# A change to a kernel

A Trainium2 kernel in raw Bass. Each change is traced through the code before it is run; then its result is given, and at the end why.

## The inputs

From the reference program:

~~~python
kernel_name = 'mk_early_fusion_embed_d1_tok_img512_r4_3cd7f2'
~~~

The reference program's inputs, by name, type and shape:

~~~text
x: float32 [8, 3, 224, 224]
x_txt: int32 [8, 512]
L0_tok_w: float32 [128, 768]
L0_tok_b: float32 [128]
L0_txt_w: float32 [50257, 128]
L0_attn_Wqkv: float32 [128, 384]
L0_attn_Wpos: float32 [128, 128]
L0_attn_u_bias: float32 [8, 16]
L0_attn_v_bias: float32 [8, 16]
L0_attn_Wproj: float32 [128, 128]
L0_attn_bproj: float32 [128]
L0_ffn_fc1_w: float32 [512, 128]
L0_ffn_fc1_b: float32 [512]
L0_ffn_fc2_w: float32 [64, 512]
L0_ffn_fc2_b: float32 [64]
~~~

## The kernel

This version passes the check below. Parts that the changes do not touch are left out, as marked.

~~~python
from contextlib import ExitStack
import concourse.bass as bass
from concourse import mybir
F32 = mybir.dt.float32
BF16 = mybir.dt.bfloat16
I32 = mybir.dt.int32
ALU = mybir.AluOpType
ACT = mybir.ActivationFunctionType
AXIS_X = mybir.AxisListType.X
BATCH = 8
CH = 128
HEADS = 8
DH = CH // HEADS
IMG = 196
TXT = 512
SEQ = IMG + TXT
TILES = 6
TP = SEQ // TILES
HALF = SEQ // 2
KP = 6
HID = 512
LOW = CH // 2
EPS = 1e-5
SCALE = DH**-0.5
GROUP = 4
ROWS = 120
STEPS = 6
SLOTS = 6
# ... lines 29 to 34 stand in the diff
    return min(ROWS, SEQ - t * ROWS)
class Tally:
    def __init__(self, sem, per, before=0):
        self.sem, self.per, self.before, self.n = sem, per, before, 0
    def start(self, it):
        self.base, self.n = it * self.per + self.before, 0
    def inc(self, instruction):
        instruction.then_inc(self.sem, 1)
# ... lines 43 to 46 left out
def alone(eng):
    eng.nop(nofuse=True)
def tiles3(ap, width):
    return ap[:, :, 0:3 * width].rearrange("p a (b c) -> p a b c", b=3)
def spread(ap, n):
    return ap.unsqueeze(2).broadcast_to([ap.shape[0], ap.shape[1], n])
def spread_to(ap, shape, axis):
    return ap.unsqueeze(axis).broadcast_to(shape)
SIDE = {"emb": 1, "emb_turn": 2, "norm_turn": 2, "proj": 4, "v": 2, "heads": 3, "back": 2, "out": 2,
        "low": 1, "fc1": 4, "fc2": 1}
# ... lines 57 to 66 stand in the diff
THIRDS_B = UNITS * THIRDS_U
LAG = 2
PV_FROM = 2
COLS = 2 * ROWS
PAIR = 2
# ... lines 72 to 77 stand in the diff
AT_OUT = (17, 18)
AT_V = (20, 21)
AT_EMB = 22
AT_EMB_TURN = (24, 25)
AT_LOW = 28
# ... lines 83 to 92 stand in the diff
def count(b, per, n):
    value = b * per + n
    return None if isinstance(value, int) and value <= 0 else value
def exists(b, n=0, per=1):
# ... lines 97 to 105 stand in the diff
        def sb(name, shape, dt=F32):
            return ctx.enter_context(nc.sbuf_tensor("s_" + name, shape, dt))
        def psum(name, shape, dt=F32):
            return ctx.enter_context(nc.psum_tensor(name, shape, dt))
# ... lines 110 to 118 stand in the diff
        shifted = [sb(f"shifted{i}", [ROWS, GROUP, SEQ]) for i in range(SHIFT_RING)]
        top = sb("top", [ROWS, GROUP])
        probs_t = [sb(f"probs_t{i}", [128, GROUP, TILES, COLS]) for i in range(2)]
# ... lines 122 to 128 stand in the diff
        fc2_t = sb("fc2_t", [128, CHUNKS, LOW])
        fc2_b = sb("fc2_b", [TP, LOW])
        w_up = sb("w_up", [LOW, HID])
        minus_half = sb("minus_half", [TP, TILES])
        early = probs_t[1][:].rearrange("p h j n -> p (h j n)")
        pe_t = early[:, 0:SEQ]
# ... lines 135 to 144 stand in the diff
        normed_t = sb("normed_t", [CH, SEQ])
        heads_all = sb("heads", [128, TILES, CH])
# ... lines 147 to 153 stand in the diff
        inv = sb("inv", [TP, 4 * GROUP])
        fin_total, fin_mean, fin_var, fin_rstd = (sb(f"fin_{x}", [TP, TILES]) for x in
                                                  ("total", "mean", "var", "rstd"))
# ... lines 157 to 163 left out
        ps_pos = psum("ps_pos", [128, 2, 512])
        ps_key = psum("ps_key", [128, 2, 512])
        ps_turn = psum("ps_turn", [128, 2, 512])
        ps_out = psum("ps_out", [128, 512])
# ... lines 168 to 183 stand in the diff
        pos_read = sem("pos_read")
        key_scored = sem("key_scored")
        summed = sem("summed")
        lowered = sem("lowered")
        turned = sem("turned")
        expd = sem("expd")
        weighed = sem("weighed")
        out_read = sem("out_read")
        filled = {job: sem(f"filled_{job}") for job in SIDE}
        emptied = {job: sem(f"emptied_{job}") for job in SIDE}
# ... lines 194 to 199 stand in the diff
        third_part = sem("third_part")
        v_spread = sem("v_spread")
        biased, fin_step, fin_centered, fin_squared, fin_var_ok, fin_rstd_ok, fin_normed = (sem(x) for x in (
            "biased", "fin_step", "fin_centered", "fin_squared", "fin_var_ok", "fin_rstd_ok", "fin_normed"))
        var_step = sem("var_step")
        low_ok, both_ok, activated, result_ok = (sem(x) for x in (
            "low_ok", "both_ok", "activated", "result_ok"))
        def reached(job, b, i=0):
            return count(b, SIDE[job], i + 1)
# ... lines 209 to 236 stand in the diff
                for half in range(2):
                    w = 2 * k + half
                    sp.wait_ge(pos_read, count(b, SLOTS_B, PAIR * (w + 1)))
                    alone(sp)
                    sp.dma_start(rows[:, PAIR * half:PAIR * (half + 1)], raw[w % RAW_RING][0:rows_of(t)]
                                 ).then_inc(raw_stored[w % RAW_RING], 16)
            def load_shifted(b, k):
                g, t = k // STEPS % UNITS, k % STEPS
                if (used := count(b, SLOTS_B, GROUP * (k - SHIFT_RING + 1))) is not None:
                    sp.wait_ge(turned, used)
                alone(sp)
                last = 2 * (k + (1 if t < STEPS - 1 else 0)) + 1
                for w in range(last - RAW_RING + 1, last + 1):
                    sp.wait_ge(raw_stored[w % RAW_RING], count(b, 16 * PAIRS_B // RAW_RING, 16 * (w // RAW_RING + 1)))
                    alone(sp)
                rows = dram["raw"][g, :, SEQ:SEQ * (SEQ + 1)].rearrange("h (n m) -> n h m", m=SEQ)
# ... lines 253 to 271 stand in the diff
                load_shifted(0, k)
            def batch(b):
                for k in range(STEPS_B):
                    if exists(b, (k + SHIFT_RING - 1) // STEPS, UNITS):
# ... lines 276 to 289 stand in the diff
            batch(BATCH - 2)
            batch(BATCH - 1)
        @block.gpsimd
        def _(pool):
            def gather(b):
                if (used := reached("emb", b - 1)) is not None:
                    pool.wait_ge(filled["emb"], used)
                alone(pool)
                pool.dma_start(patches[:], io["patches"][b]).then_inc(patches_in, 16)
                if (used := count(b, 16 * TILES, 0)) is not None:
                    pool.wait_ge(gathered, used)
# ... lines 301 to 307 stand in the diff
                    pool.indirect_dma_start(
# ... lines 309 to 326 stand in the diff
                    pool.wait_ge(weighed, used)
                alone(pool)
# ... lines 329 to 341 stand in the diff
                alone(pool)
                pool.dma_start(out[b].rearrange("(p j) c -> p j c", j=TILES), fin_h[:]
                               ).then_inc(result_stored, 16)
                pool.wait_ge(result_stored, count(b, 16, 16))
# ... lines 346 to 349 left out
            pool.memset(minus_half[:], -0.5).then_inc(presets, 1)
            gather(0)
            for i in range(RAW_RING):
# ... lines 353 to 387 stand in the diff
                if before:
                    store_result(b - 1)
            batch(0)
            with pool.Fori(1, BATCH - 2) as b:
# ... lines 392 to 398 stand in the diff
        @block.tensor
        def _(pe):
            side = {"emptied": None}
            def fill(job, b, i=0):
                if side["emptied"] is not None:
                    pe.wait_ge(*side["emptied"])
                side["emptied"] = (emptied[job], reached(job, b, i))
            def embed(b):
                fill("emb", b)
                pe.wait_ge(patches_in, count(b, 16, 16))
                for c in range(KP):
                    last = pe.matmul(ps_side[:, 0:IMG], tok_w[:, c, :], patches[:, c, :],
                                     start=(c == 0), stop=(c == KP - 1))
                last.then_inc(filled["emb"], 1)
            def turn_embedding(b, a):
                fill("emb_turn", b, a)
                pe.wait_ge(emptied["emb"], reached("emb", b))
                alone(pe)
                for i in range(3):
                    j = 3 * a + i
                    n = (IMG - j + TILES - 1) // TILES
                    last = pe.transpose(three(CH)[0:n, i, :], emb_t[:, j:IMG:TILES], ident[:])
                last.then_inc(filled["emb_turn"], 1)
            def turn_normed(b, a):
                fill("norm_turn", b, a)
                pe.wait_ge(normed_ok, count(b, 1, 1))
                for i in range(3):
                    last = pe.transpose(three(TP)[:, i, :], normed[:, 3 * a + i, :], ident[0:TP, 0:TP])
                last.then_inc(filled["norm_turn"], 1)
# ... lines 428 to 454 left out
            def project_out(b, a):
                fill("out", b, a)
                pe.wait_ge(emptied["back"], reached("back", b, 1))
                for i in range(3):
                    last = pe.matmul(three(CH)[0:TP, i, :], heads_n[:, 3 * a + i, :], w_proj[:],
                                     start=True, stop=True)
                last.then_inc(filled["out"], 1)
            def turn_low(b):
# ... lines 463 to 465 left out
                for s in range(LOWS):
                    last = pe.transpose(ps_side[0:LOW, s * TP:(s + 1) * TP], low[:, s, :], ident[0:TP, 0:TP])
# ... lines 468 to 473 left out
            def narrow(b, s):
# ... lines 475 to 477 left out
                for c in range(CHUNKS):
                    last = pe.matmul(ps_side[0:TP, s * LOW:(s + 1) * LOW], hidden[:, c, s * TP:(s + 1) * TP],
                                     fc2_t[:, c, :], start=(c == 0), stop=(c == CHUNKS - 1))
                if s == LOWS - 1:
# ... lines 482 to 506 stand in the diff
                t, hh = n // GROUP % STEPS, n % GROUP
                rows = rows_of(t)
                pe.wait_ge(lowered, count(b, SLOTS_B, n + 1))
                if (used := count(b, SLOTS_B, n)) is not None:
                    pe.wait_ge(expd, used)
                for j in range(TILES):
                    last = pe.transpose(tiles3(ps_turn, ROWS)[0:TP, j // 3, j % 3, 0:rows],
# ... lines 514 to 516 left out
            def weigh(b, m, j):
# ... lines 518 to 524 left out
                for hh in range(GROUP):
                    last = pe.matmul(ps_out[hh * VW:(hh + 1) * VW, 0:cols_], v_ones[u % UNITS][:, j, hh, :],
# ... lines 527 to 559 left out
            def batch(b):
                for n in range(SLOTS_B):
                    if exists(b, n // SLOTS_U + 1, UNITS):
                        score_positions(b, n + SLOTS_U)
# ... lines 564 to 588 stand in the diff
                if n in (1, 3):
                    turn_embedding(1, n // 2)
                if n in (20, 21):
# ... lines 592 to 615 left out
        def _(act):
            def bias_embedding(b):
                act.wait_ge(filled["emb"], reached("emb", b))
                if (used := reached("emb_turn", b - 1, 1)) is not None:
                    act.wait_ge(filled["emb_turn"], used)
                act.activation(emb_t[:], ps_side[:, 0:IMG], ACT.Identity,
# ... lines 622 to 632 stand in the diff
                    act.wait_ge(filled["proj"], used)
                if (used := count(b, 2, 0)) is not None:
                    act.wait_ge(filled["v"], used)
                act.activation(normed_t[:].rearrange("c (p a b) -> c a b p", a=2, b=3)[:, a], three(TP),
                               ACT.Copy).then_inc(emptied["norm_turn"], 1)
            def take_projection(b, i):
                act.wait_ge(filled["proj"], reached("proj", b, i))
                if i == 0:
                    act.wait_ge(filled["norm_turn"], reached("norm_turn", b, 1))
                m, a = i // 2, i % 2
# ... lines 643 to 659 stand in the diff
                    act.wait_ge(v_spread, used)
                act.activation(v_rows[:, 3 * a:3 * a + 3, :], three(CH)[0:TP], ACT.Copy
                               ).then_inc(emptied["v"], 1)
            def take_back(b, a):
                act.wait_ge(filled["back"], reached("back", b, a))
                act.activation(heads_n[:, 3 * a:3 * a + 3, :], three(TP), ACT.Copy).then_inc(emptied["back"], 1)
# ... lines 666 to 672 stand in the diff
                act.activation(low_t[:], ps_side[0:LOW, 0:LOWS * TP], ACT.Copy).then_inc(emptied["low"], 1)
            def gelu(b):
                act.wait_ge(emptied["fc1"], reached("fc1", b, 3))
                act.activation(hidden[:], hidden[:], ACT.Gelu).then_inc(activated, 1)
            def read_positions(b, n):
                w, t, hh = n // PAIR, n // GROUP % STEPS, n % PAIR
# ... lines 679 to 682 left out
                rows = rows_of(t)
                act.activation(raw[w % RAW_RING][0:rows, hh, 1:SEQ + 1].rearrange("p (a n) -> p a n", a=2),
                               ps_pos[0:rows, :, 0:HALF], ACT.Copy).then_inc(pos_read, 1)
            def exponentials(b, n):
                m, t, hh = n // THIRD, n // GROUP % STEPS, n % GROUP
                rows = rows_of(t)
# ... lines 689 to 692 left out
                at = t % 2 * ROWS
# ... lines 694 to 733 left out
            def batch(b):
                for n in range(SLOTS_B):
                    if exists(b, n // SLOTS_U + 1, UNITS):
# ... lines 737 to 765 stand in the diff
                    square(1)
                if n in (20, 21):
# ... lines 768 to 782 left out
        def _(dve):
            means = Tally(mean_step, 2)
            fin = Tally(fin_step, 8)
            def place_embedding(b, a):
                dve.wait_ge(gathered, count(b, 16 * TILES, 16 * TILES))
                dve.wait_ge(filled["emb_turn"], reached("emb_turn", b, a))
                whole = IMG // TILES
                if a == 0:
                    last = dve.tensor_copy(h[0:whole + 1, 0:3, :], three(CH)[0:whole + 1])
                else:
                    dve.tensor_copy(h[0:whole, 3:6, :], three(CH)[0:whole])
                    rest_tiles = IMG % TILES - 3
                    last = dve.tensor_copy(h[whole:whole + 1, 3:3 + rest_tiles, :],
                                           three(CH)[whole:whole + 1, 0:rest_tiles])
                last.then_inc(emptied["emb_turn"], 1)
            def means_of(b):
                means.start(b)
                dve.wait_ge(emptied["emb_turn"], reached("emb_turn", b, 1))
                m = means.inc(dve.reduce_sum(total[:], h[:], AXIS_X))
                dve.wait_ge(mean_step, m)
                means.inc(dve.tensor_scalar(mean[:], total[:], 1.0 / CH, None, ALU.mult))
# ... lines 804 to 838 stand in the diff
                dve.wait_ge(fin_step, m)
                dve.tensor_tensor(heads[:, 2 * c:2 * c + 2, :].rearrange("p j (x d) -> p (j x) d", d=DH),
                                  src[:, :, 0:DH], spread(inv[:], DH), ALU.mult).then_inc(emptied["heads"], 1)
            def add_projection(b, a):
                dve.wait_ge(biased, count(b, 1, 1))
                dve.wait_ge(filled["out"], reached("out", b, a))
                dve.tensor_tensor(fin_h[:, 3 * a:3 * a + 3, :], fin_h[:, 3 * a:3 * a + 3, :],
                                  three(CH)[0:TP], ALU.add).then_inc(emptied["out"], 1)
# ... lines 847 to 942 left out
                    result(b - 1)
            def batch(b):
# ... lines 945 to 967 stand in the diff
            batch(BATCH - 2)
            batch(BATCH - 1)
# ... lines 970 to 986 left out
    return np.stack([np.sin(ang), np.cos(ang)], axis=-1).reshape(SEQ, CH).T
def interpolation(np):
    pos = np.linspace(0.0, 1.0, CH, dtype=np.float32) * np.float32(LOW - 1)
    i0 = np.clip(np.floor(pos).astype(np.int32), 0, LOW - 2)
    w = pos - i0.astype(np.float32)
    m = np.zeros((CH, LOW), np.float32)
# ... lines 993 to 998 stand in the diff
    from concourse.bass_utils import run_bass_kernel_spmd
    x = np.asarray(inputs["x"])
# ... lines 1001 to 1005 left out
    arrays = {
        "patches": patches,
        "index": index.reshape(BATCH, TP, TILES),
        "table": np.asarray(inputs["L0_txt_w"]),
        "tok_w": np.asarray(inputs["L0_tok_w"]).T.reshape(KP, 128, CH).transpose(1, 0, 2),
# ... lines 1011 to 1018 stand in the diff
        "interp_t": interpolation(np),
        "fc1_t": np.asarray(inputs["L0_ffn_fc1_w"]).T,
# ... lines 1021 to 1026 left out
    io = {name: nc.dram_tensor(name, a.shape, mybir.dt.from_np(a.dtype), kind="ExternalInput").ap()
# ... lines 1028 to 1031 left out
~~~

## The check

Each version is built for the chip and then run in the instruction-level simulator with its race detector on. The run must end, and the outputs must be finite and agree with the reference within bounds. A version can fail by a data race, a semaphore race, a deadlock, NaN or inf, wrong values, a read of memory that it has not written, or a refusal by the build. The simulator fills memory that was never written with NaN and refuses most reads of bytes that still belong to an earlier tile. The race detector takes semaphore waits and drains, with what follows from them, as order. Queue order serves between TensorE's matmuls and transposes, except in the row-tile case below; on another engine it does not order a compute instruction's write after an earlier compute instruction's read, whatever the distance. It also counts as data races, when nothing orders them, two engines on one PSUM bank and 32-partition quadrant, reads included; two matmuls from different row tiles of one tiling mode into one bank and quadrant; and two Pool instructions in which different Q7 cores both read or both write the same 16 partitions, the cores being counted from each operand's start partition. A wait on an engine's compute instruction covers its earlier compute instructions. Most reads of SBUF or PSUM bytes last written under another tensor's name are refused, padding included.

## Change 1, to the kernel above

~~~diff
--- before.py
+++ after.py
@@ -29,6 +29,7 @@
 Q_PARTS = (0, 0, 0, 1, 1, 2)
 K_PARTS = (0, 1, 2, 0, 1, 0)
 PACKED = SLOTS * DH
+EXTRA = 3
 VW = 32
 UNITS = HEADS // GROUP
 def rows_of(t):
@@ -57,10 +58,11 @@
 HALF_TILES = TILES // 2
 CHUNKS = HID // 128
 LOWS = TILES // 2
-SPLITS = (0, 1, 2)
-SPLIT_QV, SPLIT_QU, SPLIT_K = SPLITS
+SPLITS = (0, 1)
+SPLIT_Q, SPLIT_K = SPLITS
 SLOTS_U = STEPS * GROUP
 SLOTS_B = UNITS * SLOTS_U
+HALF_Q = STEPS // 2 * ROWS
 STEPS_B = UNITS * STEPS
 THIRD = 2 * GROUP
 THIRDS_U = SLOTS_U // THIRD
@@ -72,6 +74,7 @@
 RAW_RING = 3
 PAIRS_B = SLOTS_B // PAIR
 SHIFT_RING = 3
+PRESETS = 1 + RAW_RING + 2 * UNITS
 AT_PROJ = (0, 1, 2, 3)
 AT_HEADS = (10, 11, 12)
 AT_BACK = (14, 15)
@@ -83,10 +86,10 @@
 AT_FC1 = (29, 30, 31, 32)
 AT_FC2 = (36, 37, 38)
 AT_NORM_TURN = (40, 41)
-AT_FIRST = (2, 5, 8)
-AT_REST = (3, 6, 9)
-AT_SECOND = (4, 7, 10)
-AT_LAST = (5, 8, 11)
+AT_FIRST = (2, 5)
+AT_REST = (3, 6)
+AT_SECOND = (4, 7)
+AT_LAST = (5, 8)
 AT_FIN_MEAN, AT_FIN_CENTER, AT_FIN_SQUARE, AT_FIN_VAR, AT_FIN_NORM, AT_FIN_LOW = 19, 20, 22, 23, 25, 26
 AT_GELU = 34
 AT_MEAN, AT_CENTER, AT_SQUARE, AT_VAR, AT_NORM = 27, 29, 30, 31, 34
@@ -97,9 +100,9 @@
     return not isinstance(b, int) or 0 <= b * per + n < BATCH * per
 def layer(nc, io, out):
     dram = {name: nc.dram_tensor("scratch_" + name, shape, dt, kind="Internal").ap() for name, shape, dt in (
-        ("h", (BATCH, TP, TILES * CH), F32),
-        ("qk", (BATCH, 3, 3, CH, SEQ), BF16),
+        ("qk", (BATCH, 2, 3, CH, SEQ), BF16),
         ("pos", (3, CH, SEQ), BF16),
+        ("bias", (3, HEADS, SEQ), BF16),
         ("raw", (UNITS, GROUP, SEQ * (SEQ + 1)), F32),
     )}
     with ExitStack() as ctx:
@@ -110,9 +113,8 @@
         def sem(name):
             return ctx.enter_context(nc.semaphore(name))
         ident = sb("ident", [128, 128])
-        pos_pack = sb("pos_pack", [PACKED, HEADS, SEQ], BF16)
-        qv_pack = [sb(f"qv_pack{g}", [PACKED, GROUP, SEQ], BF16) for g in range(UNITS)]
-        qu_pack = [sb(f"qu_pack{g}", [PACKED, GROUP, SEQ], BF16) for g in range(UNITS)]
+        pos_pack = sb("pos_pack", [PACKED + EXTRA, HEADS, SEQ], BF16)
+        q_pack = [sb(f"q_pack{g}", [PACKED + EXTRA, GROUP, SEQ], BF16) for g in range(UNITS)]
         k_pack = [sb(f"k_pack{g}", [PACKED, GROUP, SEQ], BF16) for g in range(UNITS)]
         v_ones = [sb(f"v_ones{g}", [TP, TILES, GROUP, VW]) for g in range(UNITS)]
         raw = [sb(f"raw{i}", [ROWS, PAIR, SEQ + 1]) for i in range(RAW_RING)]
@@ -122,7 +124,7 @@
         out_t = [sb(f"out_t{g}", [128, SEQ]) for g in range(UNITS)]
         tok_w = sb("tok_w", [128, KP, CH])
         w_qkv = sb("w_qkv", [CH, 3 * CH])
-        cols = sb("cols", [CH, 3])
+        cols = sb("cols", [CH, 2])
         w_proj = sb("w_proj", [CH, CH])
         b_proj = sb("b_proj", [TP, CH])
         fc1_b = sb("fc1_b", [128, CHUNKS])
@@ -135,10 +137,16 @@
         w_pos = early[:, 720:720 + CH]
         fc1_t = early[:, 1024:1024 + HID]
         interp_t = early[:, 1536:1536 + LOW]
+        u_heads = early[:, 1600:1600 + HEADS]
+        v_heads = early[:, 1608:1608 + HEADS]
+        v_less_u = early[:, 1616:1616 + HEADS]
+        bias_x = early[0:HEADS, 1632:1632 + SEQ]
+        bias_rest = early[0:HEADS, 2352:2352 + SEQ]
+        bias_parts = sb("bias_parts", [HEADS, 3, SEQ], BF16)
         patches = sb("patches", [128, KP, IMG])
         index = sb("index", [TP, TILES], I32)
         emb_t = sb("emb_t", [CH, IMG])
-        h = sb("h", [TP, TILES, CH])
+        h, h_next, h_now = (sb(name, [TP, TILES, CH]) for name in ("h", "h_next", "h_now"))
         total, mean, var, rstd = (sb(f"{x}", [TP, TILES]) for x in ("total", "mean", "var", "rstd"))
         normed_all = sb("normed", [128, TILES, CH])
         normed = normed_all[0:TP]
@@ -147,7 +155,10 @@
         heads = heads_all[0:TP]
         q_x = normed_all[:].rearrange("p j c -> p (j c)")[:, 0:SEQ]
         k_x = heads_all[:].rearrange("p j c -> p (j c)")[:, 0:SEQ]
-        rest = sb("rest", [CH, SEQ])
+        scratch = sb("scratch", [128, TILES, CH])
+        rest = scratch[:].rearrange("p j c -> p (j c)")[:, 0:SEQ]
+        squares = scratch[0:TP]
+        pos_rest = early[:, 3072:3072 + SEQ]
         parts = [sb(f"parts{i}", [CH, 3, SEQ], BF16) for i in range(2)]
         v_rows = sb("v_rows", [TP, TILES, CH])
         fin_h = sb("fin_h", [TP, TILES, CH])
@@ -168,16 +179,14 @@
         ps_side = psum("ps_side", [128, 512])
         def three(width):
             return ps_side[:, 0:3 * width].rearrange("p (b c) -> p b c", b=3)
-        consts_in = sem("consts_in")
+        consts_in, finish_consts_in = sem("consts_in"), sem("finish_consts_in")
         pos_in = sem("pos_in")
         presets = sem("presets")
-        patches_in, index_in, gathered, fin_h_in = (sem(x) for x in (
-            "patches_in", "index_in", "gathered", "fin_h_in"))
-        qv_in = [sem(f"qv_in{g}") for g in range(UNITS)]
-        qu_in = [sem(f"qu_in{g}") for g in range(UNITS)]
+        patches_in, index_in, gathered = (sem(x) for x in ("patches_in", "index_in", "gathered"))
+        q_in = [[sem(f"q_in{g}_{half}") for half in range(2)] for g in range(UNITS)]
         k_in = [sem(f"k_in{g}") for g in range(UNITS)]
         shifted_in = [sem(f"shifted_in{i}") for i in range(SHIFT_RING)]
-        pos_stored, h_stored, result_stored = (sem(x) for x in ("pos_stored", "h_stored", "result_stored"))
+        pos_stored, result_stored = sem("pos_stored"), sem("result_stored")
         parts_stored = [sem(f"parts_stored{i}") for i in range(2)]
         raw_stored = [sem(f"raw_stored{i}") for i in range(RAW_RING)]
         pos_scored = sem("pos_scored")
@@ -194,6 +203,9 @@
         pos_projected, up_done, up_ok = (sem(x) for x in ("pos_projected", "up_done", "up_ok"))
         mean_step, centered_ok, squared, var_ok, rstd_ok, normed_ok = (sem(x) for x in (
             "mean_step", "centered_ok", "squared", "var_ok", "rstd_ok", "normed_ok"))
+        h_kept, h_moved = sem("h_kept"), sem("h_moved")
+        bias_made, bias_step, bias_parted = sem("bias_made"), sem("bias_step"), sem("bias_parted")
+        no_bias = sem("no_bias")
         first_part = sem("first_part")
         rest_ok = sem("rest_ok")
         second_part = sem("second_part")
@@ -209,28 +221,27 @@
         block = ctx.enter_context(nc.Block())
         @block.sync
         def _(sp):
-            def load_pack(dst, src, parts_of, g, arrived):
+            def load_pack(dst, src, parts_of, g, at, arrived):
                 for s, part in enumerate(parts_of):
-                    src_heads = src[part, g * GROUP * DH:(g + 1) * GROUP * DH]
-                    sp.dma_start(dst[s * DH:(s + 1) * DH], src_heads.rearrange("(h d) n -> d h n", d=DH)
+                    src_heads = src[part, g * GROUP * DH:(g + 1) * GROUP * DH, at]
+                    sp.dma_start(dst[s * DH:(s + 1) * DH, :, at], src_heads.rearrange("(h d) n -> d h n", d=DH)
                                  ).then_inc(arrived, 16)
-            def load_qv(b, g):
-                if (used := count(b, SLOTS_B, SLOTS_U * (g - 1))) is not None:
-                    sp.wait_ge(pos_scored, used)
+            def load_q(b, g, half):
+                used_by = SLOTS_U * (g - UNITS) + SLOTS_U // 2 * (half + 1)
+                if (used := count(b, SLOTS_B, used_by)) is not None:
+                    sp.wait_ge(key_scored, used)
+                    alone(sp)
+                sp.wait_ge(parts_stored[SPLIT_Q], count(b, 16, 16))
                 alone(sp)
-                sp.wait_ge(parts_stored[0], count(b, 32, 16))
-                alone(sp)
-                load_pack(qv_pack[g], dram["qk"][b, SPLIT_QV], Q_PARTS, g, qv_in[g])
-            def load_qk(b, g):
+                at = slice(0, HALF_Q) if half == 0 else slice(HALF_Q, SEQ)
+                load_pack(q_pack[g], dram["qk"][b, SPLIT_Q], Q_PARTS, g, at, q_in[g][half])
+            def load_k(b, g):
                 if (used := count(b, SLOTS_B, SLOTS_U * (g - 1))) is not None:
                     sp.wait_ge(key_scored, used)
+                    alone(sp)
+                sp.wait_ge(parts_stored[SPLIT_K], count(b, 16, 16))
                 alone(sp)
-                sp.wait_ge(parts_stored[1], count(b, 16, 16))
-                alone(sp)
-                load_pack(qu_pack[g], dram["qk"][b, SPLIT_QU], Q_PARTS, g, qu_in[g])
-                sp.wait_ge(parts_stored[0], count(b, 32, 32))
-                alone(sp)
-                load_pack(k_pack[g], dram["qk"][b, SPLIT_K], K_PARTS, g, k_in[g])
+                load_pack(k_pack[g], dram["qk"][b, SPLIT_K], K_PARTS, g, slice(0, SEQ), k_in[g])
             def store_raw(b, k):
                 g, t = k // STEPS % UNITS, k % STEPS
                 rows = dram["raw"][g].rearrange("h (n w) -> n h w", w=SEQ + 1)[t * ROWS:t * ROWS + rows_of(t)]
@@ -253,19 +264,23 @@
                 sp.dma_start(shifted[k % SHIFT_RING][0:rows_of(t)], rows[t * ROWS:t * ROWS + rows_of(t)]
                              ).then_inc(shifted_in[k % SHIFT_RING], 16)
             for dst, src in ((pe_t, io["pe_t"]), (w_pos, io["w_pos"]), (cols[:], io["cols"]),
-                             (tok_w[:], io["tok_w"]), (ident[:], io["ident"]), (w_qkv[:], io["w_qkv"]),
-                             (fc1_t, io["fc1_t"]), (interp_t, io["interp_t"]), (w_proj[:], io["w_proj"]),
+                             (u_heads, io["u_heads"]), (v_heads, io["v_heads"]), (ident[:], io["ident"]),
+                             (tok_w[:], io["tok_w"]), (w_qkv[:], io["w_qkv"])):
+                sp.dma_start(dst, src).then_inc(consts_in, 16)
+            for dst, src in ((fc1_t, io["fc1_t"]), (interp_t, io["interp_t"]), (w_proj[:], io["w_proj"]),
                              (fc1_b[:], io["fc1_b"]), (fc2_t[:], io["fc2_t"]),
                              (b_proj[:], io["b_proj"].partition_broadcast(TP)),
                              (fc2_b[:], io["fc2_b"].partition_broadcast(TP))):
-                sp.dma_start(dst, src).then_inc(consts_in, 16)
-            load_qv(0, 0)
-            sp.wait_ge(pos_stored, 16)
+                sp.dma_start(dst, src).then_inc(finish_consts_in, 16)
+            sp.wait_ge(pos_stored, 32)
             for s, part in enumerate(K_PARTS):
                 src = dram["pos"][part].rearrange("(h d) n -> d h n", d=DH)
                 sp.dma_start(pos_pack[s * DH:(s + 1) * DH], src).then_inc(pos_in, 16)
-            load_qv(0, 1)
-            load_qk(0, 0)
+            sp.dma_start(pos_pack[PACKED:PACKED + EXTRA], dram["bias"]).then_inc(pos_in, 16)
+            for g in range(UNITS):
+                for half in range(2):
+                    load_q(0, g, half)
+            load_k(0, 0)
             for k in range(STEPS):
                 store_raw(0, k)
             for k in range(SHIFT_RING - 1):
@@ -276,14 +291,18 @@
                         load_shifted(b, k + SHIFT_RING - 1)
                     if exists(b, k // STEPS + 1, UNITS):
                         store_raw(b, k + STEPS)
-                    if k == 0:
-                        load_qk(b, 1)
-                    if k == 4 and exists(b + 1):
-                        load_qv(b + 1, 0)
+                    if k == 0 and not (isinstance(b, int) and b == 0):
+                        load_q(b, 1, 1)
+                    if k == 1:
+                        load_k(b, 1)
+                    if k == 3 and exists(b + 1):
+                        load_q(b + 1, 0, 0)
                     if k == 6 and exists(b + 1):
-                        load_qv(b + 1, 1)
+                        load_q(b + 1, 0, 1)
                     if k == 7 and exists(b + 1):
-                        load_qk(b + 1, 0)
+                        load_k(b + 1, 0)
+                    if k == 9 and exists(b + 1):
+                        load_q(b + 1, 1, 0)
             batch(0)
             with sp.Fori(1, BATCH - 2) as b:
                 batch(b)
@@ -301,7 +320,8 @@
                 alone(pool)
                 pool.dma_start(index[:], io["index"][b]).then_inc(index_in, 16)
                 if (used := count(b, 1, 0)) is not None:
-                    pool.wait_ge(normed_ok, used)
+                    pool.wait_ge(centered_ok, used)
+                    pool.wait_ge(h_kept, used)
                 pool.wait_ge(index_in, count(b, 16, 16))
                 alone(pool)
                 for j in range(TILES):
@@ -309,18 +329,22 @@
                         h[:, j, :], None, io["table"],
                         bass.IndirectOffsetOnAxis(ap=index[:, j:j + 1], axis=0),
                     ).then_inc(gathered, 16)
-            def store_h(b):
+            def keep_h(b):
                 pool.wait_ge(emptied["emb_turn"], reached("emb_turn", b, 1))
                 alone(pool)
-                pool.dma_start(dram["h"][b], h[:]).then_inc(h_stored, 16)
+                pool.tensor_copy(h_next[:], h[:]).then_inc(h_kept, 1)
+            def move_h(b):
+                pool.wait_ge(h_kept, count(b, 1, 1))
+                alone(pool)
+                pool.tensor_copy(h_now[:], h_next[:]).then_inc(h_moved, 1)
             def inverse_root(b, src, ready, dst, done):
                 pool.wait_ge(ready, count(b, 1, 1))
                 pool.tensor_tensor(dst[:], src[:], minus_half[:], ALU.pow).then_inc(done, 1)
             def store_parts(b, t):
-                pool.wait_ge(third_part, count(b, 3, 1 + t + 1))
+                pool.wait_ge(third_part, count(b, 2, 1 + t + 1))
                 alone(pool)
-                pool.dma_start(dram["qk"][b, t].rearrange("s c n -> c s n"), parts[t % 2][:]
-                               ).then_inc(parts_stored[t % 2], 16)
+                pool.dma_start(dram["qk"][b, t].rearrange("s c n -> c s n"), parts[t][:]
+                               ).then_inc(parts_stored[t], 16)
             def spread_v(b, g):
                 pool.wait_ge(emptied["v"], reached("v", b, 1))
                 if (used := count(b, THIRDS_B, THIRDS_U * (g - 1))) is not None:
@@ -329,13 +353,9 @@
                 pool.tensor_copy(v_ones[g][:, :, :, 0:DH],
                                  v_rows[:, :, g * GROUP * DH:(g + 1) * GROUP * DH]
                                  .rearrange("p j (h d) -> p j h d", h=GROUP)).then_inc(v_spread, 1)
-            def load_fin_h(b):
-                pool.wait_ge(h_stored, count(b, 16, 16))
-                alone(pool)
-                pool.dma_start(fin_h[:], dram["h"][b]).then_inc(fin_h_in, 16)
             def add_bias(b):
-                pool.wait_ge(fin_h_in, count(b, 16, 16))
-                pool.tensor_tensor(fin_h[:], fin_h[:], spread_to(b_proj[:], [TP, TILES, CH], 1),
+                pool.wait_ge(h_moved, count(b, 1, 1))
+                pool.tensor_tensor(fin_h[:], h_now[:], spread_to(b_proj[:], [TP, TILES, CH], 1),
                                    ALU.add).then_inc(biased, 1)
             def store_result(b):
                 pool.wait_ge(result_ok, count(b, 1, 1))
@@ -353,35 +373,35 @@
                 pool.memset(raw[i][:, :, 0:1], 0.0).then_inc(presets, 1)
             for g in range(UNITS):
                 pool.memset(v_ones[g][:], 1.0).then_inc(presets, 1)
-            pool.wait_ge(presets, 1 + RAW_RING + UNITS)
             pool.wait_ge(third_part, 1)
             pool.dma_start(dram["pos"].rearrange("s c n -> c s n"), parts[1][:]).then_inc(pos_stored, 16)
-            store_h(0)
+            keep_h(0)
+            gather(1)
             rstd_of_front(0)
-            for t in SPLITS:
-                store_parts(0, t)
-            gather(1)
+            store_parts(0, SPLIT_Q)
+            pool.wait_ge(bias_parted, 2)
+            pool.dma_start(dram["bias"].rearrange("s h n -> h s n"), bias_parts[:]).then_inc(pos_stored, 16)
+            store_parts(0, SPLIT_K)
             spread_v(0, 0)
-            store_h(1)
             rstd_of_front(1)
-            pool.wait_ge(consts_in, 16 * 13)
+            pool.wait_ge(finish_consts_in, 16 * 7)
             def batch(b):
                 before, next_, after = exists(b - 1), exists(b + 1), exists(b + 2)
                 if before:
-                    load_fin_h(b - 1)
                     add_bias(b - 1)
+                move_h(b)
                 if next_:
-                    store_parts(b + 1, SPLIT_QV)
+                    keep_h(b + 1)
+                if after:
+                    gather(b + 2)
+                if next_:
+                    store_parts(b + 1, SPLIT_Q)
                 spread_v(b, 1)
                 if next_:
-                    store_parts(b + 1, SPLIT_QU)
                     store_parts(b + 1, SPLIT_K)
-                if after:
-                    gather(b + 2)
                 if before:
                     rstd_of_finish(b - 1)
                 if after:
-                    store_h(b + 2)
                     rstd_of_front(b + 2)
                 if next_:
                     spread_v(b + 1, 0)
@@ -392,7 +412,6 @@
                 batch(b)
             batch(BATCH - 2)
             batch(BATCH - 1)
-            load_fin_h(BATCH - 1)
             add_bias(BATCH - 1)
             rstd_of_finish(BATCH - 1)
             store_result(BATCH - 1)
@@ -482,25 +501,24 @@
                     last.then_inc(filled["fc2"], 1)
             def score_positions(b, n):
                 g, t, hh = n // SLOTS_U % UNITS, n // GROUP % STEPS, n % GROUP
-                if t == 0 and hh == 0:
-                    pe.wait_ge(qv_in[g], count(b, 16 * SLOTS, 16 * SLOTS * (n // SLOTS_B + 1)))
+                if t in (0, STEPS // 2) and hh == 0:
+                    pe.wait_ge(q_in[g][t // (STEPS // 2)], count(b, 16 * SLOTS, 16 * SLOTS * (n // SLOTS_B + 1)))
                 if (used := count(b, SLOTS_B, n)) is not None:
                     pe.wait_ge(pos_read, used)
                 rows = rows_of(t)
                 for a in range(2):
-                    last = pe.matmul(ps_pos[0:rows, a, 0:HALF], qv_pack[g][:, hh, t * ROWS:t * ROWS + rows],
+                    last = pe.matmul(ps_pos[0:rows, a, 0:HALF], q_pack[g][:, hh, t * ROWS:t * ROWS + rows],
                                      pos_pack[:, g * GROUP + hh, a * HALF:(a + 1) * HALF], start=True, stop=True)
                 last.then_inc(pos_scored, 1)
             def score_keys(b, n):
                 g, t, hh = n // SLOTS_U, n // GROUP % STEPS, n % GROUP
                 if t == 0 and hh == 0:
-                    pe.wait_ge(qu_in[g], count(b, 16 * SLOTS, 16 * SLOTS))
                     pe.wait_ge(k_in[g], count(b, 16 * SLOTS, 16 * SLOTS))
                 if (used := count(b, SLOTS_B, n)) is not None:
                     pe.wait_ge(summed, used)
                 rows = rows_of(t)
                 for a in range(2):
-                    last = pe.matmul(ps_key[0:rows, a, 0:HALF], qu_pack[g][:, hh, t * ROWS:t * ROWS + rows],
+                    last = pe.matmul(ps_key[0:rows, a, 0:HALF], q_pack[g][0:PACKED, hh, t * ROWS:t * ROWS + rows],
                                      k_pack[g][:, hh, a * HALF:(a + 1) * HALF], start=True, stop=True)
                 last.then_inc(key_scored, 1)
             def turn(b, n):
@@ -564,25 +582,30 @@
                     score_keys(b, n)
                     tail(b, n)
                     side_jobs(b, n)
-            def front(b):
-                embed(b)
-                for a in range(2):
-                    turn_embedding(b, a)
-                for a in range(2):
-                    turn_normed(b, a)
-            pe.wait_ge(consts_in, 16 * 13)
+            pe.wait_ge(consts_in, 16 * 8)
             for a in range(2):
                 last = pe.matmul(ps_pos[:, a, 0:HALF], w_pos, pe_t[:, a * HALF:(a + 1) * HALF],
                                  start=True, stop=True)
             last.then_inc(pos_projected, 1)
-            pe.matmul(ps_key[0:LOW, 0, :], interp_t, fc1_t, start=True, stop=True).then_inc(up_done, 1)
-            front(0)
+            embed(0)
+            for a in range(2):
+                turn_embedding(0, a)
+            pe.wait_ge(no_bias, 1)
+            pe.wait_ge(first_part, 1)
+            for a in range(2):
+                last = pe.matmul(ps_turn[0:HEADS, a, 0:HALF], v_less_u, rest[:, a * HALF:(a + 1) * HALF],
+                                 start=True, stop=True)
+            last.then_inc(bias_made, 1)
+            for a in range(2):
+                turn_normed(0, a)
             for i in range(4):
                 project(0, i)
             for a in range(2):
                 project_v(0, a)
-            pe.wait_ge(first_part, 1)
-            pe.wait_ge(pos_in, 16 * SLOTS)
+            pe.wait_ge(finish_consts_in, 16 * 7)
+            pe.matmul(ps_key[0:LOW, 0, :], interp_t, fc1_t, start=True, stop=True).then_inc(up_done, 1)
+            pe.wait_ge(pos_in, 16 * (SLOTS + 1))
+            pe.wait_ge(presets, PRESETS)
             embed(1)
             for n in range(SLOTS_U):
                 score_positions(0, n)
@@ -622,11 +645,7 @@
                                bias=cols[:, 0:1]).then_inc(emptied["emb"], 1)
             def square(b):
                 act.wait_ge(centered_ok, count(b, 1, 1))
-                if (used := count(b, 3, 0)) is not None:
-                    act.wait_ge(rest_ok, used)
-                if (used := count(b, 1, -2)) is not None:
-                    act.wait_ge(both_ok, used)
-                act.activation(normed, h[:], ACT.Square).then_inc(squared, 1)
+                act.activation(squares, normed, ACT.Square).then_inc(squared, 1)
             def take_normed(b, a):
                 act.wait_ge(filled["norm_turn"], reached("norm_turn", b, a))
                 if (used := count(b, 4, 0)) is not None:
@@ -643,17 +662,16 @@
                 act.activation((q_x, k_x)[m][:, a * HALF:(a + 1) * HALF], ps_side[:, 0:HALF],
                                ACT.Copy).then_inc(emptied["proj"], 1)
             def first(b, t):
-                if (used := count(b, 16 * (1, 2)[t % 2 == 0], 16 * (t == 2))) is not None:
-                    act.wait_ge(parts_stored[t % 2], used)
-                if t == SPLIT_QU:
-                    act.wait_ge(pos_stored, 16)
-                act.wait_ge(emptied["proj"], reached("proj", b, 3 if t == SPLIT_K else 1))
-                bias = {SPLIT_QV: cols[:, 2:3], SPLIT_QU: cols[:, 1:2], SPLIT_K: 0.0}[t]
-                act.activation(parts[t % 2][:, 0, :], k_x if t == SPLIT_K else q_x, ACT.Identity,
-                               bias=bias).then_inc(first_part, 1)
+                if (used := count(b, 16, 0)) is not None:
+                    act.wait_ge(parts_stored[t], used)
+                if t == SPLIT_K:
+                    act.wait_ge(pos_stored, 32)
+                act.wait_ge(emptied["proj"], reached("proj", b, (1, 3)[t]))
+                act.activation(parts[t][:, 0, :], (q_x, k_x)[t], ACT.Identity, bias=(cols[:, 1:2], 0.0)[t]
+                               ).then_inc(first_part, 1)
             def second(b, t):
-                act.wait_ge(rest_ok, count(b, 3, 1 + t + 1))
-                act.activation(parts[t % 2][:, 1, :], rest[:], ACT.Copy).then_inc(second_part, 1)
+                act.wait_ge(rest_ok, count(b, 2, 1 + t + 1))
+                act.activation(parts[t][:, 1, :], rest, ACT.Copy).then_inc(second_part, 1)
             def take_v(b, a):
                 act.wait_ge(filled["v"], reached("v", b, a))
                 if (used := count(b, UNITS, 0)) is not None:
@@ -666,7 +684,7 @@
             def fin_square(b):
                 act.wait_ge(fin_centered, count(b, 1, 1))
                 if exists(b + 2):
-                    act.wait_ge(rest_ok, count(b, 3, 1 + 8))
+                    act.wait_ge(rest_ok, count(b, 2, 1 + 5))
                 act.activation(normed, heads, ACT.Square).then_inc(fin_squared, 1)
             def take_low(b):
                 act.wait_ge(filled["low"], reached("low", b))
@@ -737,29 +755,36 @@
                         read_positions(b, n + SLOTS_U)
                     tail(b, n)
                     side_jobs(b, n)
-            act.wait_ge(consts_in, 16 * 13)
+            act.wait_ge(consts_in, 16 * 8)
             act.wait_ge(pos_projected, 1)
-            pos_x = rest[:].rearrange("c (a n) -> c a n", a=2)
+            pos_x = rest.rearrange("c (a n) -> c a n", a=2)
             act.activation(parts[1][:, 0, :].rearrange("c (a n) -> c a n", a=2), ps_pos[:, :, 0:HALF],
                            ACT.Copy)
             act.activation(pos_x, ps_pos[:, :, 0:HALF], ACT.Copy).then_inc(first_part, 1)
+            bias_embedding(0)
+            act.wait_ge(rest_ok, 1)
+            act.activation(parts[1][:, 1, :], pos_rest, ACT.Copy).then_inc(second_part, 1)
+            act.wait_ge(bias_made, 1)
+            act.activation(bias_x.rearrange("c (a n) -> c a n", a=2), ps_turn[0:HEADS, :, 0:HALF], ACT.Copy)
+            act.activation(bias_parts[:, 0, :].rearrange("c (a n) -> c a n", a=2), ps_turn[0:HEADS, :, 0:HALF],
+                           ACT.Copy).then_inc(bias_parted, 1)
+            square(0)
+            for a in range(2):
+                take_normed(0, a)
+            for i in range(2):
+                take_projection(0, i)
+            first(0, SPLIT_Q)
+            for i in range(2, 4):
+                take_projection(0, i)
+            second(0, SPLIT_Q)
+            first(0, SPLIT_K)
+            second(0, SPLIT_K)
+            for a in range(2):
+                take_v(0, a)
             act.wait_ge(up_done, 1)
             act.activation(w_up[:], ps_key[0:LOW, 0, :], ACT.Copy, scale=0.5).then_inc(up_ok, 1)
-            act.wait_ge(rest_ok, 1)
-            act.activation(parts[1][:, 1, :], rest[:], ACT.Copy).then_inc(second_part, 1)
-            bias_embedding(0)
-            square(0)
-            for a in range(2):
-                take_normed(0, a)
-            for i in range(4):
-                take_projection(0, i)
-            for t in SPLITS:
-                first(0, t)
-                second(0, t)
-            for a in range(2):
-                take_v(0, a)
             bias_embedding(1)
-            act.wait_ge(presets, 1 + RAW_RING + UNITS)
+            act.wait_ge(presets, PRESETS)
             for n in range(SLOTS_U):
                 read_positions(0, n)
                 if n == 12:
@@ -804,35 +829,33 @@
                 means.close()
             def center(b):
                 dve.wait_ge(mean_step, count(b, 2, 2))
-                dve.wait_ge(h_stored, count(b, 16, 16))
-                dve.tensor_tensor(h[:], h[:], spread(mean[:], CH), ALU.subtract).then_inc(centered_ok, 1)
+                dve.tensor_tensor(normed, h[:], spread(mean[:], CH), ALU.subtract).then_inc(centered_ok, 1)
             def variance(b):
                 dve.wait_ge(squared, count(b, 1, 1))
-                dve.reduce_sum(total[:], normed, AXIS_X).then_inc(var_step, 1)
+                dve.reduce_sum(total[:], squares, AXIS_X).then_inc(var_step, 1)
                 dve.wait_ge(var_step, count(b, 1, 1))
                 dve.tensor_scalar(var[:], total[:], 1.0 / CH, EPS, ALU.mult, ALU.add).then_inc(var_ok, 1)
             def normalize(b):
                 dve.wait_ge(rstd_ok, count(b, 1, 1))
-                dve.tensor_tensor(normed, h[:], spread(rstd[:], CH), ALU.mult).then_inc(normed_ok, 1)
+                dve.tensor_tensor(normed, normed, spread(rstd[:], CH), ALU.mult).then_inc(normed_ok, 1)
             def take_rest(b, t):
-                dve.wait_ge(first_part, count(b, 3, 1 + t + 1))
-                dve.wait_ge(third_part, count(b, 3, 1 + t))
+                dve.wait_ge(first_part, count(b, 2, 1 + t + 1))
+                dve.wait_ge(third_part, count(b, 2, 1 + t))
                 if t == SPLIT_K:
-                    ins = dve.tensor_tensor(rest[:], k_x, parts[0][:, 0, :], ALU.subtract)
+                    ins = dve.tensor_tensor(rest, k_x, parts[t][:, 0, :], ALU.subtract)
                 else:
-                    bias = {SPLIT_QV: cols[:, 2:3], SPLIT_QU: cols[:, 1:2]}[t]
-                    ins = dve.scalar_tensor_tensor(out=rest[:], in0=q_x, scalar=bias, in1=parts[t % 2][:, 0, :],
+                    ins = dve.scalar_tensor_tensor(out=rest, in0=q_x, scalar=cols[:, 1:2], in1=parts[t][:, 0, :],
                                                    op0=ALU.add, op1=ALU.subtract)
                 ins.then_inc(rest_ok, 1)
             def third(b, t):
-                dve.wait_ge(second_part, count(b, 3, 1 + t + 1))
-                dve.tensor_tensor(parts[t % 2][:, 2, :], rest[:], parts[t % 2][:, 1, :],
-                                  ALU.subtract).then_inc(third_part, 1)
+                dve.wait_ge(second_part, count(b, 2, 1 + t + 1))
+                dve.tensor_tensor(parts[t][:, 2, :], rest, parts[t][:, 1, :], ALU.subtract
+                                  ).then_inc(third_part, 1)
             def divide_heads(b, c):
                 if c == 0:
                     fin.start(b)
                     if exists(b + 2):
-                        dve.wait_ge(rest_ok, count(b, 3, 1 + 9))
+                        dve.wait_ge(rest_ok, count(b, 2, 1 + 6))
                 dve.wait_ge(filled["heads"], reached("heads", b, c))
                 src = ps_side[0:TP].rearrange("p (x w) -> p x w", w=VW)
                 m = fin.inc(dve.reciprocal(inv[:], src[:, :, DH]))
@@ -945,23 +968,37 @@
                 for n in range(SLOTS_B):
                     sum_and_lower(b, n)
                     side_jobs(b, n)
-            def front(b):
-                for a in range(2):
-                    place_embedding(b, a)
-                means_of(b)
-                center(b)
-                variance(b)
-                normalize(b)
-            dve.wait_ge(consts_in, 16 * 13)
+            dve.wait_ge(consts_in, 16 * 8)
+            for g in range(UNITS):
+                dve.memset(q_pack[g][PACKED:PACKED + EXTRA], 1.0).then_inc(presets, 1)
+            dve.tensor_tensor(v_less_u, v_heads, u_heads, ALU.subtract).then_inc(no_bias, 1)
             dve.wait_ge(first_part, 1)
-            dve.tensor_tensor(rest[:], rest[:], parts[1][:, 0, :], ALU.subtract).then_inc(rest_ok, 1)
+            dve.tensor_tensor(pos_rest, rest, parts[1][:, 0, :], ALU.subtract).then_inc(rest_ok, 1)
             dve.wait_ge(second_part, 1)
-            dve.tensor_tensor(parts[1][:, 2, :], rest[:], parts[1][:, 1, :], ALU.subtract).then_inc(third_part, 1)
-            front(0)
+            dve.tensor_tensor(parts[1][:, 2, :], pos_rest, parts[1][:, 1, :], ALU.subtract).then_inc(third_part, 1)
+            for a in range(2):
+                place_embedding(0, a)
+            means_of(0)
+            center(0)
+            variance(0)
+            dve.wait_ge(bias_parted, 1)
+            b = dve.tensor_tensor(bias_rest, bias_x, bias_parts[:, 0, :], ALU.subtract)
+            b.then_inc(bias_step, 1)
+            dve.wait_ge(bias_step, 1)
+            dve.tensor_copy(bias_parts[:, 1, :], bias_rest).then_inc(bias_step, 1)
+            dve.wait_ge(bias_step, 2)
+            dve.tensor_tensor(bias_parts[:, 2, :], bias_rest, bias_parts[:, 1, :], ALU.subtract
+                              ).then_inc(bias_parted, 1)
+            normalize(0)
             for t in SPLITS:
                 take_rest(0, t)
                 third(0, t)
-            front(1)
+            for a in range(2):
+                place_embedding(1, a)
+            means_of(1)
+            center(1)
+            variance(1)
+            normalize(1)
             batch(0)
             with dve.Fori(1, BATCH - 2) as b:
                 batch(b)
@@ -993,6 +1030,11 @@
     m[np.arange(CH), i0] = np.float32(1.0) - w
     m[np.arange(CH), i0 + 1] += w
     return m
+def by_head(np, bias):
+    columns = np.zeros((CH, HEADS), np.float32)
+    for head in range(HEADS):
+        columns[head * DH:(head + 1) * DH, head] = np.asarray(bias)[head]
+    return columns
 def kernel(**inputs):
     import numpy as np
     import concourse.bacc as bacc
@@ -1011,8 +1053,10 @@
         "w_qkv": np.asarray(inputs["L0_attn_Wqkv"]),
         "w_pos": np.asarray(inputs["L0_attn_Wpos"]),
         "pe_t": position_table(np),
-        "cols": np.stack([np.asarray(inputs["L0_tok_b"]), np.asarray(inputs["L0_attn_u_bias"]).reshape(-1),
-                          np.asarray(inputs["L0_attn_v_bias"]).reshape(-1)], axis=1),
+        "cols": np.stack([np.asarray(inputs["L0_tok_b"]), np.asarray(inputs["L0_attn_u_bias"]).reshape(-1)],
+                         axis=1),
+        "u_heads": by_head(np, inputs["L0_attn_u_bias"]),
+        "v_heads": by_head(np, inputs["L0_attn_v_bias"]),
         "ident": np.eye(128, dtype=np.float32),
         "w_proj": np.asarray(inputs["L0_attn_Wproj"]),
         "b_proj": np.asarray(inputs["L0_attn_bproj"]),
~~~

### Trace

1. The diff, in order.
   - Constants: `EXTRA = 3`, two splits instead of three, `HALF_Q = 360`, `PRESETS = 1 + 3 + 4 = 8`, shorter `AT_*` lists.
   - DRAM: `h` goes, `bias` (3, 8, 708) comes, and `qk` holds two splits.
   - SBUF: `pos_pack` and `q_pack` have 99 partitions. There are views in `early`, plus `bias_parts`, `h_next`, `h_now` and `scratch` (with `rest` and `squares`).
   - Semaphores: `finish_consts_in`, `q_in`, `h_kept`, `h_moved`, `bias_*`, `no_bias`; `h_stored` and `fin_h_in` go.
   - SP: `load_q` by halves, `load_k`, split constant loads, a bias row load.
   - Pool: `keep_h` and `move_h` replace the DRAM copy of `h`; the own-engine `presets` wait goes.
   - PE: a bias matmul into `ps_turn`; the `up_done` matmul moves later; K = 99 for positions.
   - ACT and DVE: `square` writes `squares`, `center` writes `normed`; bias parts are made; counts go from 3 to 2 per batch.
   - Host: `by_head`, two-column `cols`.

2. Constants and space in `early`. It is 4*6*240 = 5760 wide. The views sit at 1600, 1608, 1616, 1632 to 2340, 2352 to 3060 and 3072 to 3780, with no overlap with `interp_t`, which ends at 1600. First loads: pe_t, w_pos, cols, u_heads, v_heads, ident, tok_w, w_qkv make 8, matching `16 * 8`. The second list makes 7, matching `16 * 7`. `pos_in` gets 6 + 1 loads, matching `16 * (SLOTS + 1)`.

3. Does K = 99 compute the right score? `q_pack` holds q + u in its first 96 rows and ones in rows 96 to 98; `pos_pack` rows 96 to 98 hold three bf16 parts of (v - u)·pos. The sum is (q + v)·pos. The key product uses `q_pack[g][0:PACKED, ...]`, so the ones stay out. Row 96 is a quadrant start, and DVE memsets those rows before `presets` reaches 8, which PE waits for. The value is right.

4. Bias chain. PE reads `rest` after `wait_ge(first_part, 1)` and `v_less_u` after `no_bias`. ACT waits `bias_made`, writes `bias_x` and part 0, and increments `bias_parted`. DVE waits 1, makes part 1 and part 2 with its `bias_step` waits between, and raises `bias_parted` to 2. Pool waits 2 before its DMA. The two increments are ordered by DVE's own wait. ACT's `square(0)`, which overwrites `scratch`, follows `bias_made` and `rest_ok` 1, so both readers of the position values are finished.

5. Start-up deadlock? PE's bias matmul needs `turn_embedding(0, 1)`, which needs DVE's `place_embedding(0, 0)`, which follows `second_part` from ACT; ACT has done `bias_embedding(0)` by then. Pool's `gather(1)` waits `centered_ok` 1, and `center(0)` needs nothing that comes after it on Pool. `store_parts(0, SPLIT_Q)` precedes the bias DMA, while ACT's `first(0, SPLIT_K)` waits `pos_stored` 32 only after `second(0, SPLIT_Q)`. The chain moves.

6. Pool no longer waits for its own memsets. Does `inverse_root` read `minus_half` unordered? `gather(1)` executes `pool.wait_ge(h_kept, used)` with used = 1, and that increment belongs to a Pool copy issued after the memsets. A wait on a compute instruction covers the earlier compute instructions of its engine, and `rstd_of_front(0)` comes after. Ordered; the same wait serves `spread_v(0, 0)` over `v_ones`.

7. `center` now writes `normed`, which shares bytes with `q_x` and `fin_square`'s output. In batch b, `center(b + 2)` runs at n = 29. The reader `take_rest(b + 1, 0)` is covered by `third_part` waits, ACT's `first` by `first_part`. Earlier DVE reads of the finish at 23 to 26 are covered by the wait on `mean_step`, raised at 27. The lines that make `both_ok` are left out, so its engine is not settled here. `squares` against `rest`: ACT's `square` waits `centered_ok`, a DVE increment after `third`; `variance` waits its own `var_step` before any later `take_rest`. These close.

8. Counts. In batch b, `rest_ok` starts at 2b + 3 and ends at 2b + 5. `fin_square(b - 1)` waits 2(b - 1) + 6 = 2b + 4, the Q read; `divide_heads(b - 1, 0)` waits 2b + 5, the K read. Both agree with the aliases.

9. The new Pool copies in `batch(0)`. The order is `move_h(0)`, `keep_h(1)`, `gather(2)`.
   - `move_h(0)`: `wait_ge(h_kept, 1)`, then `tensor_copy(h_now[:], h_next[:]).then_inc(h_moved, 1)`. It reads `h_next`.
   - `keep_h(1)`: `wait_ge(emptied["emb_turn"], 4)`, then `tensor_copy(h_next[:], h[:])`. It writes `h_next`.
   
   Is the write ordered after the read? The wait is on DVE's `place_embedding(1, 1)`. That DVE work follows `gathered` and `filled["emb_turn"]`, neither of which depends on `move_h(0)`. No wait on `h_moved` stands between; its only printed waiter is `add_bias`, which comes a batch later. `alone(pool)` is a `nop`, not a drain. On Pool, queue order does not order a compute instruction's write after an earlier compute instruction's read in this check, and the Trainium skill's GPSIMD page says that consecutive Pool instructions are not held back by one another's completion. The two accesses are unordered on all 118 partitions.

10. A second place of the same kind. In `batch(1)`, `add_bias(0)` reads `h_now` and increments `biased`; `move_h(1)` then waits `h_kept` 2, raised by `keep_h(1)` in batch 0, before `add_bias(0)`. No wait on `biased` stands in front of the write to `h_now`. A middle trip b = 4 repeats both pairs: `add_bias(3)` against `move_h(4)`, and `move_h(4)` against `keep_h(5)`. In the last batch `next_` is false, so only the `h_now` pair remains.

11. Could each core's own sequence save it? Both operands start at partition 0, so the same cores touch the same partitions, and the values would probably come out right. The check counts order, however, not values, and between compute instructions queue order serves only on TensorE.

12. Remaining places. `gather(b + 2)` waits `centered_ok` and `h_kept` at b + 2, so the readers of `h` are done. In `load_q(b, 1, 0)` for the next batch at k = 9, the `key_scored` count covers the half that is overwritten, and position reads came a unit earlier on PE. `ps_key` after `up_done`: `pos_read` increments follow `w_up` on ACT, and PE waits for them before scoring keys. These hold.

13. Weighing. The forecast is a data race: the write of `h_next` by `keep_h(1)` against the read by `move_h(0)`, met in the first batch on every schedule, with `h_now` next. Nothing met earlier fails in the build or start-up. The remaining doubt is whether the detector is more lenient towards same-core Pool copies than its description.

Verdict before the run: it fails with a data race (chance of passing: 13 in 100).

### Result

The version failed with a data race.

~~~text
RaceCondition: Single-core race (core 0)
WRITE(s_h_next) without proper synchronization with prior op READ(s_h_next) which is Pool instruction #36, but this WRITE is only synchronized with Pool instructions through #30.
Prior Instruction I-1284 :  PL TensorCopy out=[dt.float32@s_h_now_set:[[768, 118], [1, 768]]] in=[dt.float32@s_h_next_set:[[768, 118], [1, 768]]]  update:S[h_moved]++1
Current Instruction I-1287 :  PL TensorCopy out=[dt.float32@s_h_next_set:[[768, 118], [1, 768]]] in=[dt.float32@s_h_set:[[768, 118], [1, 768]]]  update:S[h_kept]++1
~~~

## Trying a fix

Step 9 found this: Pool #36 is the `h_next` read of `move_h(0)`, I-1287 the write of `keep_h(1)`, synchronized only through #30. The write needs a wait on `h_moved`. Step 10's `h_now` pair is the same slip and needs `biased`.

~~~diff
--- before.py
+++ after.py
@@ -331,8 +331,12 @@
                     ).then_inc(gathered, 16)
             def keep_h(b):
+                if (used := count(b, 1, 0)) is not None:
+                    pool.wait_ge(h_moved, used)
                 pool.wait_ge(emptied["emb_turn"], reached("emb_turn", b, 1))
                 alone(pool)
                 pool.tensor_copy(h_next[:], h[:]).then_inc(h_kept, 1)
             def move_h(b):
+                if (used := count(b, 1, 0)) is not None:
+                    pool.wait_ge(biased, used)
                 pool.wait_ge(h_kept, count(b, 1, 1))
                 alone(pool)
~~~

`keep_h(b + 1)` waits for `h_moved` at b + 1, raised by `move_h(b)`; `move_h(b)` waits for `biased` at b, raised by `add_bias(b - 1)`. Both increments stand earlier on Pool, so neither wait can deadlock, and batch 0 skips the second. No space is added. The main risk is a second fault hidden behind the first, above all where `normed`, `scratch` or `early` share bytes with left-out lines. Chance of passing: 80 in 100.

The patched version passed the check.

The pass confirms that the two waits remove the reported race and that no second fault shows in the check; the patched version was not run on a chip. The patch cures the fault with real completion waits. The `biased` hunk was not tested alone, so its need rests on the code. No printed line shows another place to mend.

## Why change 1 failed

The rule comes from the check's text: off TensorE, queue order does not order a compute instruction's write after an earlier compute instruction's read. `alone(pool)` adds only a `nop`. Before the change no such copies stood on Pool; `h` went through DRAM behind `h_stored` and `fin_h_in`.

On a chip, likely no harm: both operands start at partition 0, so the same cores serve the same partitions, and the GPSIMD page says a core starts the next instruction once it finishes its own share. Not run on a chip.

The trace in hindsight. The forecast was right. Step 9 decided it, with the wait value 2 + 2 = 4 on `emptied["emb_turn"]`, and step 10 found the second place.

Recounted, these hold: `PRESETS` 8, `pos_in` 7 loads, `early` 5760 wide, `rest_ok` from 2b + 3 to 2b + 5.

Step 7 left `both_ok` unsettled, because its lines are left out, and takes its batch timing from side jobs not fully printed. The pass of the patched version settles that doubt for the checker, and the failure settles the doubt of step 13 about a lenient detector.

The pair on `h_now` was not reached by the failing run; the patched version orders it by the wait on `biased`.

To carry over. When a DRAM hand-off becomes copies through single buffers on Pool, check that a wait, a chain of waits or an explicit drain orders each overwrite after the last readers of those bytes, even when such a reader is an earlier Pool instruction.
